# A change to a kernel

A Trainium2 kernel in raw Bass. Each change is traced through the code before it is run; then its result is given, and at the end why.

## The inputs

From the reference program:

~~~python
kernel_name = 'mk_adj_preln_d2_adj_512_28f7ba'
~~~

The reference program's inputs, by name, type and shape:

~~~text
x: float32 [128, 128, 512]
adj: float32 [128, 128]
L0_gnn_b: float32 [128]
L1_gnn_Wq: float32 [512, 512]
L1_gnn_bq: float32 [512]
L1_gnn_Wk: float32 [512, 512]
L1_gnn_bk: float32 [512]
L1_gnn_Wv: float32 [512, 512]
L1_gnn_bv: float32 [512]
~~~

## The kernel

This version passes the check below.

~~~python
from contextlib import ExitStack
import numpy as np
import concourse.bass as bass
from concourse import mybir
ALU = mybir.AluOpType
ACT = mybir.ActivationFunctionType
F32 = mybir.dt.float32
F16 = mybir.dt.float16
U32 = mybir.dt.uint32
AX = mybir.AxisListType
P = 128
H, HD = 8, 64
GROUP = 4
RING = 8
H_SCALE = 2.0 ** 11
W_SCALE = 2.0 ** 14
P_SCALE = 2.0 ** -21
BIAS_SHARE = 2.0 ** -8
EXP_BITS = 0x7F800000
UP_BITS = float((2 * 127 + 14) << 23)
PEAK_FLOOR = 2.0 ** -32
LOAD_AHEAD, MOMENTS_AHEAD, NORM_AHEAD, TURN_AHEAD, PREP_AHEAD, X1_AHEAD = 8, 6, 5, 5, 4, 1
ATTN_BEHIND, OUT_BEHIND, STORE_BEHIND = 5, 6, 7
DVE_RESTS = 3
def graph_layers(nc, x, adj, b0, wq, bq, wk, bk, wv, bv, out):
    B, N, D = x.shape
    assert N == P and D == H * HD and B % (2 * GROUP) == 0
    KC = D // P
    VW = HD + 1
    VP = HD + 2
    with ExitStack() as ctx:
        def sb(name, shape, dt=F32):
            return ctx.enter_context(nc.sbuf_tensor(name, shape, dt))
        def ps(name, shape, dt=F32):
            return ctx.enter_context(nc.psum_tensor(name, shape, dt))
        def sem(name):
            return ctx.enter_context(nc.semaphore(name))
        ident = sb("ident", [P, P])
        adj_sb = sb("adj_sb", [P, P])
        mask8 = sb("mask8", [P, P])
        adjT = sb("adjT", [P, 2, P], F16)
        w_raw = sb("w_raw", [P, 3, KC, D])
        w16 = sb("w16", [P, 3, 2, KC, D], F16)
        bqk = sb("bqk", [P, 2, KC])
        b0_col = sb("b0_col", [P, 1])
        bv_rows = sb("bv_rows", [P, D])
        peak = sb("peak", [P, 4])
        peak_all = sb("peak_all", [P, 4])
        pow2 = sb("pow2", [P, 4])
        up = sb("up", [P, 4])
        down = sb("down", [P, 4])
        undo = sb("undo", [P, 3])
        redo = sb("redo", [P, 2])
        score_scale = sb("score_scale", [P, 1])
        peak_floor = sb("peak_floor", [P, 4])
        bqk_peak = sb("bqk_peak", [P, 2])
        w_peak = sb("w_peak", [P, 4])
        bqk_up = sb("bqk_up", [P, 2, KC])
        minus_half = sb("minus_half", [P, 1])
        eps = sb("eps", [P, 1])
        plus_minus = sb("plus_minus", [P, 2])
        x_in = sb("x_in", [P, RING, D])
        xbv = sb("xbv", [P, D])
        x1 = sb("x1", [P, RING, D])
        y = sb("y", [P, 2, D])
        stats = sb("stats", [P, 2, 6])
        mean_var = sb("mean_var", [P, 2, 2])
        var_eps = sb("var_eps", [P, 2, 1])
        inv_std = sb("inv_std", [P, 2, 1])
        h_mul = sb("h_mul", [P, 2, 2])
        h_add = sb("h_add", [P, 2, 1])
        h32 = sb("h32", [P, 2, D])
        h16 = sb("h16", [P, 4, 2, D], F16)
        hT = sb("hT", [P, 2, 2, KC, GROUP, P], F16)
        a_max = sb("a_max", [P, RING, 1])
        c_col = sb("c_col", [P, RING, 1])
        qk32 = sb("qk32", [P, 2, GROUP * P])
        qkT = sb("qkT", [P, 2, 2, 2, KC, GROUP, P], F16)
        v16 = sb("v16", [P, 2, 2, GROUP, H, VP], F16)
        masked = sb("masked", [P, H, P])
        row_max = sb("row_max", [P, H])
        shifted = sb("shifted", [P, H, P])
        probs = sb("probs", [P, H, P])
        probs16 = sb("probs16", [P, 2, 2, H, P], F16)
        probsT = sb("probsT", [P, 2, 2, H, P], F16)
        inv_sum = sb("inv_sum", [P, 2, H // 2])
        out_scale = sb("out_scale", [P, 2, H // 2])
        attn = sb("attn", [P, 2, D])
        proj = ps("proj", [P, 4, 512])
        A_BANK, V_BANK = 2, 3
        sc = ps("sc", [P, 2, 512])
        o_ps = ps("o_ps", [P, 2, 512])
        FIRST_BANKS = (proj[:, A_BANK, :], proj[:, V_BANK, :], sc[:, 0, :], sc[:, 1, :])
        peak_rows = o_ps[:, 0, :].rearrange("p (i n) -> p i n", n=P)
        o_view = o_ps[:, :, 0:H // 2 * VW].rearrange("p t (h e) -> p t h e", e=VW)
        x_loaded = [sem(f"x_loaded{i}") for i in range(RING)]
        y_stored = [sem(f"y_stored{i}") for i in range(2)]
        adj_loaded, bias_loaded = sem("adj_loaded"), sem("bias_loaded")
        w_loaded = [sem(f"w_loaded{j}") for j in range(3)]
        ident_step, pool_const = sem("ident_step"), sem("pool_const")
        peak_done, peak_rows_ready, peak_all_done, scale_step, scale_done = (
            sem("peak_done"), sem("peak_rows_ready"), sem("peak_all_done"), sem("scale_step"), sem("scale_done"))
        floor_done = sem("floor_done")
        w_peak_done, down_done, undo_done, redo_done, bias_done, score_scale_done = (
            sem("w_peak_done"), sem("down_done"), sem("undo_done"), sem("redo_done"), sem("bias_done"), sem("score_scale_done"))
        mask_done, adjT_ready, heads_done, rests_done = sem("mask_done"), sem("adjT_ready"), sem("heads_done"), sem("rests_done")
        bn_done, mv_done, norm_step, norm_done = sem("bn_done"), sem("mv_done"), sem("norm_step"), sem("norm_done")
        h32_done, h_head_done, h_rest_done = sem("h32_done"), sem("h_head_done"), sem("h_rest_done")
        hT_done = [sem(f"hT_done{i}") for i in range(GROUP)]
        a_ready, a_evac = sem("a_ready"), sem("a_evac")
        qk_ready, qk_evac, qk_head_done, qk_rest_done = sem("qk_ready"), sem("qk_evac"), sem("qk_head_done"), sem("qk_rest_done")
        v_ready, v_head_done, v_evac = sem("v_ready"), sem("v_head_done"), sem("v_evac")
        s_ready, masked_done, max_done, shifted_done, probs_done = (
            sem("s_ready"), sem("masked_done"), sem("max_done"), sem("shifted_done"), sem("probs_done"))
        probs_head_done, probs_rest_done = sem("probs_head_done"), sem("probs_rest_done")
        probsT_done = [sem(f"probsT_done{i}") for i in range(2)]
        o_ready, inv_sum_done, out_scale_done, o_evac = sem("o_ready"), sem("inv_sum_done"), sem("out_scale_done"), sem("o_evac")
        c_done, xc_done, x1_done, y_done = sem("c_done"), sem("xc_done"), sem("x1_done"), sem("y_done")
        def wait(eng, s, count):
            if not isinstance(count, int) or count > 0:
                eng.wait_ge(s, count)
        def in_range(base, k):
            return not isinstance(base, int) or 0 <= base + k < B
        def qk_place(k, u, part):
            return qkT[:, k // GROUP % 2, part, u // KC, u % KC, :, :].rearrange("p g n -> p (g n)")
        MATRICES = (3, 0, 2, 1)
        TAIL = [(B, k) for k in range(-ATTN_BEHIND, 0)]
        pairs_of_banks = (sc, proj[:, 0:2, :])
        def wait_transposed(eng, base, k):
            eng.wait_ge(hT_done[k % GROUP], 4 * (base + k - k % GROUP) + 16)
        def slots(eng, slot, after_first=None):
            for k in range(RING):
                slot(0, k)
                if k == 0 and after_first:
                    after_first()
            with eng.Fori(RING, B - 2 * RING + 1, RING) as base:
                for k in range(RING):
                    slot(base, k)
            for k in range(RING):
                slot(B - RING, k)
        block = ctx.enter_context(nc.Block())
        @block.sync
        def _(sp):
            def load(base, k):
                if in_range(base, k):
                    wait(sp, x1_done, base + k - RING + 1)
                    sp.dma_start(x_in[:, k % RING, :], x[base + k, :, :]).then_inc(x_loaded[k % RING], 16)
            def store(base, k):
                if in_range(base, k):
                    sp.wait_ge(y_done, base + k + 1)
                    sp.dma_start(out[base + k, :, :], y[:, k % 2, :]).then_inc(y_stored[k % 2], 16)
            load(0, 0)
            sp.dma_start(adj_sb[:, :], adj).then_inc(adj_loaded, 16)
            for k in range(1, PREP_AHEAD):
                load(0, k)
            for j, w in ((0, wq), (2, wv), (1, wk)):
                sp.dma_start(w_raw[:, j, :, :], w.rearrange("(c p) n -> p c n", p=P)).then_inc(w_loaded[j], 16)
            for k in range(PREP_AHEAD, LOAD_AHEAD):
                load(0, k)
            def transpose(base, k):
                if in_range(base, k):
                    m = base + k
                    sp.wait_ge(h_rest_done, m + 1)
                    wait(sp, qk_ready, 2 * (m - m % GROUP - GROUP))
                    wait(sp, v_ready, m + 1 - 2 * GROUP)
                    sp.dma_start_transpose(
                        hT[:, k // GROUP % 2, :, :, k % GROUP, :].rearrange("p s c n -> p (s c) n"),
                        h16[:, k % 4, :, :].rearrange("p s n -> p (s n)")).then_inc(hT_done[k % GROUP], 16)
            def transpose_probs(base, k):
                if in_range(base, k):
                    sp.wait_ge(probs_rest_done, base + k + 1)
                    wait(sp, o_ready, base + k - 1)
                    sp.dma_start_transpose(probsT[:, k % 2, :, :, :].rearrange("p s h n -> p (s h) n"),
                                           probs16[:, k % 2, :, :, :].rearrange("p s h n -> p (s h n)")).then_inc(probsT_done[k % 2], 16)
            def slot(base, k):
                transpose_probs(base, k - ATTN_BEHIND)
                load(base, k + LOAD_AHEAD)
                transpose(base, k + TURN_AHEAD)
                store(base, k - STORE_BEHIND)
            for k in range(TURN_AHEAD):
                transpose(0, k)
            for k in range(B):
                slot(0, k)
            for k in range(-ATTN_BEHIND, 0):
                transpose_probs(B, k)
                store(B, k - 2)
            store(B, -2)
            store(B, -1)
            for k in range(2):
                sp.wait_ge(y_stored[k], 16 * (B // 2))
        @block.gpsimd
        def _(pool):
            pool.memset(ident[:, :], 0.0).then_inc(ident_step, 1)
            pool.memset(minus_half[:, :], -0.5).then_inc(pool_const, 1)
            pool.memset(eps[:, :], 1e-5).then_inc(pool_const, 1)
            pool.memset(plus_minus[:, 0:1], H_SCALE).then_inc(pool_const, 1)
            pool.memset(plus_minus[:, 1:2], -H_SCALE).then_inc(pool_const, 1)
            pool.memset(peak_floor[:, 2:4], PEAK_FLOOR).then_inc(floor_done, 1)
            pool.wait_ge(ident_step, 1)
            pool.affine_select(out=ident[:, :], in_=ident[:, :], compare_op=ALU.not_equal, fill=1.0, base=0,
                               pattern=[[-1, P]], channel_multiplier=1).then_inc(ident_step, 1)
            pool.wait_ge(pool_const, 4)
            def norm_scales(base, k):
                if in_range(base, k):
                    r = k % 2
                    m = base + k
                    pool.wait_ge(mv_done, m + 1)
                    pool.tensor_tensor(var_eps[:, r, :], mean_var[:, r, 1:2], eps[:, :], ALU.add).then_inc(norm_step, 1)
                    pool.wait_ge(norm_step, 3 * m + 1)
                    pool.tensor_tensor(inv_std[:, r, :], var_eps[:, r, :], minus_half[:, :],
                                       ALU.pow).then_inc(norm_step, 1)
                    pool.wait_ge(norm_step, 3 * m + 2)
                    wait(pool, h_head_done, m - 1)
                    wait(pool, h32_done, m - 1)
                    pool.tensor_tensor(h_mul[:, r, :], inv_std[:, r, :].to_broadcast([P, 2]), plus_minus[:, :],
                                       ALU.mult).then_inc(norm_step, 1)
                    pool.wait_ge(norm_step, 3 * m + 3)
                    pool.tensor_tensor(h_add[:, r, :], mean_var[:, r, 0:1], h_mul[:, r, 1:2],
                                       ALU.mult).then_inc(norm_done, 1)
            def rest(base, k):
                if in_range(base, k):
                    pool.wait_ge(h32_done, base + k + 1)
                    pool.wait_ge(h_head_done, base + k + 1)
                    if in_range(base, k - 4):
                        pool.wait_ge(a_ready, base + k - 3)
                        wait_transposed(pool, base, k - 4)
                    pool.tensor_tensor(h16[:, k % 4, 1, :], h32[:, k % 2, :], h16[:, k % 4, 0, :],
                                       ALU.subtract).then_inc(h_rest_done, 1)
            def finish(base, k):
                if in_range(base, k):
                    m = base + k
                    pool.wait_ge(o_evac, m + 1)
                    pool.wait_ge(x1_done, m + 1)
                    wait(pool, y_stored[k % 2], (m - k % 2) * 8)
                    pool.tensor_tensor(y[:, k % 2, :], attn[:, k % 2, :], x1[:, k % RING, :],
                                       ALU.add).then_inc(y_done, 1)
            def add_c(base, k):
                if in_range(base, k):
                    m = base + k
                    wait(pool, y_done, m - RING + 1)
                    wait(pool, x1_done, m)
                    pool.tensor_tensor(xbv[:, :], x_in[:, k % RING, :], bv_rows[:, :], ALU.add).then_inc(xc_done, 1)
                    pool.wait_ge(xc_done, m + 1)
                    pool.wait_ge(c_done, m + 1)
                    pool.tensor_tensor(x1[:, k % RING, :], xbv[:, :],
                                       c_col[:, k % RING, :].to_broadcast([P, D]), ALU.add).then_inc(x1_done, 1)
            def qk_rest(base, k, u):
                if in_range(base, k):
                    count = 2 * (base + k) + u % 2 + 1
                    pool.wait_ge(qk_evac, count)
                    pool.wait_ge(qk_head_done, count)
                    pool.tensor_tensor(qk_place(k, u, 1), qk32[:, u % 2, :], qk_place(k, u, 0),
                                       ALU.subtract).then_inc(qk_rest_done, 1)
            for k in range(PREP_AHEAD):
                norm_scales(0, k)
            pool.wait_ge(h_rest_done, DVE_RESTS)
            for k in range(DVE_RESTS, NORM_AHEAD):
                rest(0, k)
                norm_scales(0, k + 1)
            pool.wait_ge(bias_loaded, 64)
            for k in range(X1_AHEAD):
                add_c(0, k)
            assert (NORM_AHEAD, MOMENTS_AHEAD) == (5, 6)
            def slot(base, k):
                u = 2 * (k % GROUP)
                add_c(base, k + X1_AHEAD)
                rest(base, k + NORM_AHEAD)
                qk_rest(base, k, u)
                norm_scales(base, k + MOMENTS_AHEAD)
                qk_rest(base, k, u + 1)
                finish(base, k - OUT_BEHIND)
            slots(pool, slot)
            for k in range(-OUT_BEHIND, 0):
                finish(B, k)
        @block.scalar
        def _(act):
            def normalise(base, k):
                if in_range(base, k):
                    m = base + k
                    act.wait_ge(norm_done, m + 1)
                    wait(act, h_rest_done, m - 1)
                    if in_range(base, k - 4):
                        act.wait_ge(a_ready, m - 3)
                        wait_transposed(act, base, k - 4)
                    args = dict(scale=h_mul[:, k % 2, 0:1], bias=h_add[:, k % 2, :])
                    nc.scalar.activation(h32[:, k % 2, :], x_in[:, k % RING, :], ACT.Relu, **args).then_inc(h32_done, 1)
                    nc.scalar.activation(h16[:, k % 4, 0, :], x_in[:, k % RING, :], ACT.Relu, **args).then_inc(h_head_done, 1)
            def qk_out(base, k, u):
                if in_range(base, k):
                    count = 2 * (base + k) + u % 2 + 1
                    if isinstance(base, int) and base == 0 and k % GROUP % 2 == 0 and k < GROUP:
                        act.wait_ge(bias_done, u // KC + 1)
                    act.wait_ge(qk_ready, count)
                    place = proj[:, u % 2, :]
                    bias = bqk_up[:, u // KC, u % KC:u % KC + 1]
                    nc.scalar.activation(qk_place(k, u, 0), place, ACT.Identity, scale=P_SCALE, bias=bias).then_inc(qk_head_done, 1)
                    wait(act, qk_rest_done, count - 2)
                    nc.scalar.activation(qk32[:, u % 2, :], place, ACT.Identity, scale=P_SCALE, bias=bias).then_inc(qk_evac, 1)
            def v_head(base, k):
                if in_range(base, k):
                    act.wait_ge(v_ready, base + k + 1)
                    nc.scalar.activation(v16[:, 0, k // GROUP % 2, k % GROUP, :, 0:HD],
                                         proj[:, V_BANK, :].rearrange("p (h d) -> p h d", d=HD),
                                         ACT.Copy, scale=P_SCALE).then_inc(v_head_done, 1)
            def exps(base, k):
                if in_range(base, k):
                    m = base + k
                    act.wait_ge(shifted_done, m + 1)
                    wait(act, probsT_done[k % 2], (m - k % 2) * 8)
                    nc.scalar.activation(probs16[:, k % 2, 0, :, :], shifted[:, :, :], ACT.Exp, scale=HD ** -0.5).then_inc(probs_head_done, 1)
                    wait(act, probs_rest_done, m)
                    nc.scalar.activation(probs[:, :, :], shifted[:, :, :], ACT.Exp, scale=HD ** -0.5).then_inc(probs_done, 1)
            def c_of(base, k):
                if in_range(base, k):
                    m = base + k
                    if isinstance(base, int) and m == 0:
                        act.wait_ge(down_done, 1)
                    act.wait_ge(a_evac, m + 1)
                    wait(act, x1_done, m - RING + 1)
                    nc.scalar.activation(c_col[:, k % RING, :], a_max[:, k % RING, :], ACT.Relu, scale=down[:, 3:4],
                                         bias=b0_col[:, :]).then_inc(c_done, 1)
            def w_head(j, batch):
                act.wait_ge(scale_done, batch + 1)
                for c in range(KC):
                    nc.scalar.activation(w16[:, j, 0, c, :], w_raw[:, j, c, :], ACT.Identity, scale=up[:, j:j + 1]).then_inc(heads_done, 1)
            act.dma_start(b0_col[:, :], b0.rearrange("(p a) -> p a", a=1)).then_inc(bias_loaded, 16)
            act.dma_start(bqk[:, 0, :], bq.rearrange("(c p) -> p c", p=P), allow_slow_non_contiguous=True).then_inc(bias_loaded, 16)
            act.dma_start(bqk[:, 1, :], bk.rearrange("(c p) -> p c", p=P), allow_slow_non_contiguous=True).then_inc(bias_loaded, 16)
            act.dma_start(bv_rows[:, :], bv.partition_broadcast(P)).then_inc(bias_loaded, 16)
            normalise(0, 0)
            act.wait_ge(scale_done, 1)
            act.wait_ge(adjT_ready, 1)
            nc.scalar.activation(adjT[:, 0, :], proj[:, A_BANK, 0:P], ACT.Identity, scale=up[:, 3:4]).then_inc(heads_done, 1)
            for k in range(1, PREP_AHEAD):
                normalise(0, k)
            w_head(0, 1)
            normalise(0, 4)
            w_head(2, 2)
            act.wait_ge(bias_loaded, 64)
            for k in range(X1_AHEAD):
                c_of(0, k)
            def slot(base, k):
                u = 2 * (k % GROUP)
                v_head(base, k - 1)
                c_of(base, k + X1_AHEAD)
                normalise(base, k + NORM_AHEAD)
                qk_out(base, k, u)
                exps(base, k - ATTN_BEHIND)
                qk_out(base, k, u + 1)
            slots(act, slot, after_first=lambda: w_head(1, 3))
            v_head(B, -1)
            for graph in TAIL:
                exps(*graph)
        @block.vector
        def _(dve):
            def stats_of(base, k):
                if in_range(base, k):
                    m = base + k
                    dve.wait_ge(x_loaded[k % RING], 16 * 1 + (m - k % RING) * 2)
                    nc.vector.bn_stats(stats[:, k % 2, :], x_in[:, k % RING, :]).then_inc(bn_done, 1)
            def moments_wait(base, k):
                if in_range(base, k):
                    dve.wait_ge(bn_done, base + k + 1)
                    wait(dve, norm_done, base + k - 1)
            def moments_of(base, k):
                if in_range(base, k):
                    nc.vector.bn_aggr(mean_var[:, k % 2, :], stats[:, k % 2, :]).then_inc(mv_done, 1)
            def adjacency_out(base, k):
                if in_range(base, k):
                    m = base + k
                    dve.wait_ge(a_ready, m + 1)
                    wait(dve, c_done, m - RING + 1)
                    nc.vector.tensor_reduce(a_max[:, k % RING, :], proj[:, A_BANK, :], AX.X, ALU.max).then_inc(a_evac, 1)
            def v_rest(base, k):
                if in_range(base, k):
                    dve.wait_ge(v_head_done, base + k + 1)
                    nc.vector.scalar_tensor_tensor(
                        v16[:, 1, k // GROUP % 2, k % GROUP, :, 0:HD],
                        proj[:, V_BANK, :].rearrange("p (h d) -> p h d", d=HD), P_SCALE,
                        v16[:, 0, k // GROUP % 2, k % GROUP, :, 0:HD], ALU.mult, ALU.subtract).then_inc(v_evac, 1)
            def probs_rest(base, k):
                if in_range(base, k):
                    dve.wait_ge(probs_head_done, base + k + 1)
                    dve.wait_ge(probs_done, base + k + 1)
                    nc.vector.tensor_tensor(probs16[:, k % 2, 1, :, :], probs[:, :, :], probs16[:, k % 2, 0, :, :],
                                            ALU.subtract).then_inc(probs_rest_done, 1)
            def softmax_shift(base, k, banks=sc):
                if in_range(base, k):
                    m = base + k
                    wait(dve, shifted_done, m)
                    dve.wait_ge(s_ready, m + 1)
                    nc.vector.scalar_tensor_tensor(masked[:, :, :], banks[:, :, :].rearrange("p t (h n) -> p (t h) n", n=P),
                                                   score_scale[:, :], mask8[:, :].unsqueeze(1).to_broadcast([P, H, P]),
                                                   ALU.mult, ALU.add).then_inc(masked_done, 1)
                    dve.wait_ge(masked_done, m + 1)
                    nc.vector.tensor_reduce(row_max[:, :], masked[:, :, :], AX.X, ALU.max).then_inc(max_done, 1)
                    dve.wait_ge(max_done, m + 1)
                    wait(dve, probs_done, m)
                    nc.vector.tensor_tensor(shifted[:, :, :], masked[:, :, :],
                                            row_max[:, :].unsqueeze(2).to_broadcast([P, H, P]), ALU.subtract).then_inc(shifted_done, 1)
            def attention_out(base, k):
                if in_range(base, k):
                    m = base + k
                    dve.wait_ge(o_ready, m + 1)
                    nc.vector.reciprocal(inv_sum[:, :, :], o_view[:, :, :, HD]).then_inc(inv_sum_done, 1)
                    dve.wait_ge(inv_sum_done, m + 1)
                    nc.vector.tensor_scalar(out_scale[:, :, :], inv_sum[:, :, :], undo[:, 2:3], None,
                                            ALU.mult).then_inc(out_scale_done, 1)
                    dve.wait_ge(out_scale_done, m + 1)
                    wait(dve, y_done, m - 1)
                    nc.vector.tensor_tensor(attn[:, k % 2, :].rearrange("p (t h d) -> p t h d", t=2, d=HD),
                                            o_view[:, :, :, 0:HD],
                                            out_scale[:, :, :].unsqueeze(3).to_broadcast([P, 2, H // 2, HD]),
                                            ALU.mult).then_inc(o_evac, 1)
            def moments(k):
                stats_of(0, k)
                moments_wait(0, k)
                moments_of(0, k)
            def peak_of(j, parts):
                nc.vector.tensor_reduce(w_peak[:, j:j + 1], parts, AX.X, ALU.max, apply_absolute_value=True).then_inc(w_peak_done, 1)
            def floored(j, i):
                dve.wait_ge(w_peak_done, i + 1)
                nc.vector.scalar_tensor_tensor(peak[:, j:j + 1], peak_floor[:, j:j + 1], BIAS_SHARE, w_peak[:, j:j + 1],
                                               ALU.mult, ALU.max).then_inc(peak_done, 1)
            def w_peak_of(j, i):
                dve.wait_ge(w_loaded[j], 16)
                peak_of(j, w_raw[:, j, :, :].rearrange("p c n -> p (c n)"))
                floored(j, i)
            def scales_of(i):
                c = slice(MATRICES[i], MATRICES[i] + 1)
                dve.wait_ge(peak_rows_ready, i + 1)
                nc.vector.tensor_reduce(peak_all[:, c], peak_rows[:, i, :], AX.X, ALU.max).then_inc(peak_all_done, 1)
                dve.wait_ge(peak_all_done, i + 1)
                nc.vector.tensor_scalar(pow2[:, c].bitcast(U32), peak_all[:, c].bitcast(U32), EXP_BITS, None,
                                        ALU.bitwise_and).then_inc(scale_step, 1)
                dve.wait_ge(scale_step, i + 1)
                nc.vector.tensor_scalar(up[:, c].bitcast(U32), pow2[:, c].bitcast(U32), -1.0, UP_BITS,
                                        ALU.mult, ALU.add).then_inc(scale_done, 1)
                nc.vector.tensor_scalar(down[:, c], pow2[:, c], 1.0 / (W_SCALE * H_SCALE), None, ALU.mult).then_inc(down_done, 1)
            def projection_scales(j, i):
                dve.wait_ge(down_done, i + 1)
                nc.vector.tensor_scalar(undo[:, j:j + 1], down[:, j:j + 1], 1.0 / P_SCALE, None, ALU.mult).then_inc(undo_done, 1)
                if j < 2:
                    dve.wait_ge(scale_done, i + 1)
                    nc.vector.tensor_scalar(redo[:, j:j + 1], up[:, j:j + 1], H_SCALE * P_SCALE, None, ALU.mult).then_inc(redo_done, 1)
                    dve.wait_ge(redo_done, j + 1)
                    nc.vector.tensor_scalar(bqk_up[:, j, :], bqk[:, j, :], redo[:, j:j + 1], None, ALU.mult).then_inc(bias_done, 1)
            def w_rest(j, i):
                for c in range(KC):
                    dve.wait_ge(heads_done, 2 + KC * (i - 1) + c)
                    last = nc.vector.scalar_tensor_tensor(w16[:, j, 1, c, :], w_raw[:, j, c, :], up[:, j:j + 1],
                                                          w16[:, j, 0, c, :], ALU.mult, ALU.subtract)
                last.then_inc(rests_done, 1)
            def first_rest(k):
                dve.wait_ge(h32_done, k + 1)
                dve.wait_ge(h_head_done, k + 1)
                nc.vector.tensor_tensor(h16[:, k, 1, :], h32[:, k % 2, :], h16[:, k, 0, :], ALU.subtract).then_inc(h_rest_done, 1)
            def first_adjacency_out(k):
                dve.wait_ge(a_ready, k + 1)
                nc.vector.tensor_reduce(a_max[:, k, :], FIRST_BANKS[k], AX.X, ALU.max).then_inc(a_evac, 1)
            moments(0)
            dve.wait_ge(adj_loaded, 16)
            dve.wait_ge(floor_done, 1)
            peak_of(3, adj_sb[:, :])
            floored(3, 0)
            moments(1)
            scales_of(0)
            stats_of(0, 2)
            dve.wait_ge(scale_done, 1)
            dve.wait_ge(heads_done, 1)
            nc.vector.scalar_tensor_tensor(adjT[:, 1, :], proj[:, A_BANK, 0:P], up[:, 3:4], adjT[:, 0, :],
                                           ALU.mult, ALU.subtract).then_inc(rests_done, 1)
            moments_wait(0, 2)
            moments_of(0, 2)
            nc.vector.tensor_scalar(mask8[:, :], adj_sb[:, :], 0.0, -8e9, ALU.is_equal, ALU.mult).then_inc(mask_done, 1)
            nc.vector.memset(v16[:, 0, :, :, :, HD:VW].rearrange("p a g h e -> p (a g h) e"), 1.0).then_inc(mask_done, 1)
            moments(3)
            first_rest(0)
            dve.wait_ge(bias_loaded, 64)
            nc.vector.tensor_reduce(bqk_peak[:, :], bqk[:, :, :], AX.X, ALU.max, apply_absolute_value=True).then_inc(w_peak_done, 1)
            dve.wait_ge(w_peak_done, 2)
            nc.vector.tensor_scalar(peak_floor[:, 0:2], bqk_peak[:, :], PEAK_FLOOR, None, ALU.max).then_inc(floor_done, 1)
            first_rest(1)
            first_adjacency_out(0)
            first_rest(2)
            first_adjacency_out(1)
            dve.wait_ge(floor_done, 2)
            w_peak_of(0, 2)
            first_adjacency_out(2)
            scales_of(1)
            projection_scales(0, 1)
            w_rest(0, 1)
            moments(4)
            w_peak_of(2, 3)
            first_adjacency_out(3)
            scales_of(2)
            projection_scales(2, 2)
            w_rest(2, 2)
            w_peak_of(1, 4)
            moments(5)
            scales_of(3)
            projection_scales(1, 3)
            dve.wait_ge(mask_done, 2)
            dve.wait_ge(undo_done, 3)
            def k_rest():
                w_rest(1, 3)
                nc.vector.tensor_tensor(score_scale[:, :], undo[:, 0:1], undo[:, 1:2], ALU.mult).then_inc(score_scale_done, 1)
                dve.wait_ge(score_scale_done, 1)
            def slot(base, k):
                softmax_shift(base, k - ATTN_BEHIND)
                v_rest(base, k - 1)
                stats_of(base, k + MOMENTS_AHEAD)
                moments_wait(base, k + MOMENTS_AHEAD)
                probs_rest(base, k - ATTN_BEHIND)
                adjacency_out(base, k + PREP_AHEAD)
                moments_of(base, k + MOMENTS_AHEAD)
                attention_out(base, k - OUT_BEHIND)
            slots(dve, slot, after_first=k_rest)
            v_rest(B, -1)
            softmax_shift(*TAIL[0], pairs_of_banks[0])
            for i, (base, k) in enumerate(TAIL):
                if i + 1 < len(TAIL):
                    softmax_shift(*TAIL[i + 1], pairs_of_banks[(i + 1) % 2])
                probs_rest(base, k)
                attention_out(base, k - 1)
            attention_out(*TAIL[-1])
        @block.tensor
        def _(pe):
            PAIRS = ((0, 0), (0, 1), (1, 0))
            def adjacency(base, k):
                if in_range(base, k):
                    pe.wait_ge(h_rest_done, base + k + 1)
                    wait(pe, a_evac, base + k)
                    for i, (s, t) in enumerate(PAIRS):
                        last = nc.tensor.matmul(proj[:, A_BANK, :], adjT[:, s, :], h16[:, k % 4, t, :],
                                                start=(i == 0), stop=(i == 2))
                    last.then_inc(a_ready, 1)
            def qk_chunk(base, k, u):
                if in_range(base, k):
                    if u == 0:
                        for i in range(GROUP):
                            wait_transposed(pe, base, k + i)
                    if isinstance(base, int) and base == 0 and k < GROUP:
                        pe.wait_ge(rests_done, 2 if u < KC else 4)
                    wait(pe, qk_evac, 2 * (base + k) - 1 + u % 2)
                    j, col = u // KC, u % KC
                    for c in range(KC):
                        for i, (s, t) in enumerate(PAIRS):
                            last = nc.tensor.matmul(proj[:, u % 2, :], w16[:, j, s, c, col * P:(col + 1) * P],
                                                    hT[:, k // GROUP % 2, t, c, :, :].rearrange("p g n -> p (g n)"),
                                                    start=(c == 0 and i == 0), stop=(c == KC - 1 and i == 2))
                    last.then_inc(qk_ready, 1)
            def v_rows(base, k):
                if in_range(base, k):
                    if isinstance(base, int) and base + k == 0:
                        pe.wait_ge(rests_done, 3)
                    wait(pe, v_evac, base + k)
                    for c in range(KC):
                        for i, (s, t) in enumerate(PAIRS):
                            last = nc.tensor.matmul(proj[:, V_BANK, :], hT[:, k // GROUP % 2, s, c, k % GROUP, :],
                                                    w16[:, 2, t, c, :], start=(c == 0 and i == 0),
                                                    stop=(c == KC - 1 and i == 2))
                    last.then_inc(v_ready, 1)
            def scores(base, k, banks=sc):
                if in_range(base, k):
                    m = base + k
                    pe.wait_ge(qk_rest_done, 2 * (m - k % GROUP + GROUP))
                    if banks is sc:
                        wait(pe, masked_done, m)
                    for c in range(KC):
                        for i, (s, t) in enumerate(PAIRS):
                            for half in range(2):
                                rows = slice(half * HD, half * HD + HD)
                                last = nc.tensor.matmul(banks[:, half, c * P:(c + 1) * P],
                                                        qkT[rows, k // GROUP % 2, s, 0, c, k % GROUP, :],
                                                        qkT[rows, k // GROUP % 2, t, 1, c, k % GROUP, :],
                                                        start=(i == 0), stop=(i == 2))
                    last.then_inc(s_ready, 1)
            def probs_times_v(base, k):
                if in_range(base, k):
                    m = base + k
                    pe.wait_ge(probsT_done[k % 2], (m - k % 2) * 8 + 16)
                    pe.wait_ge(v_evac, m + 1)
                    wait(pe, o_evac, m)
                    for h in range(H):
                        for i, (s, t) in enumerate(PAIRS):
                            w = HD if t else VW
                            last = nc.tensor.matmul(o_view[:, h // 4, h % 4, 0:w], probsT[:, k % 2, s, h % 2 * 4 + h // 2, :],
                                                    v16[:, t, k // GROUP % 2, k % GROUP, h, 0:w],
                                                    start=(i == 0), stop=(i == 2))
                    last.then_inc(o_ready, 1)
            def peak_to_rows(i):
                c = MATRICES[i]
                pe.wait_ge(peak_done, i + 1)
                nc.tensor.matmul(peak_rows[:, i, :], peak[:, c:c + 1].to_broadcast([P, P]), ident[:, :],
                                 start=True, stop=True).then_inc(peak_rows_ready, 1)
            def first_adjacency(k):
                pe.wait_ge(h_rest_done, k + 1)
                for i, (s, t) in enumerate(PAIRS):
                    last = nc.tensor.matmul(FIRST_BANKS[k], adjT[:, s, :], h16[:, k, t, :],
                                            start=(i == 0), stop=(i == 2))
                last.then_inc(a_ready, 1)
            pe.wait_ge(ident_step, 2)
            pe.wait_ge(adj_loaded, 16)
            nc.tensor.transpose(proj[:, A_BANK, 0:P], adj_sb[:, :], ident[:, :]).then_inc(adjT_ready, 1)
            peak_to_rows(0)
            pe.wait_ge(rests_done, 1)
            first_adjacency(0)
            first_adjacency(1)
            first_adjacency(2)
            peak_to_rows(1)
            first_adjacency(3)
            def slot(base, k):
                u = 2 * (k % GROUP)
                scores(base, k - ATTN_BEHIND)
                qk_chunk(base, k, u)
                if isinstance(base, int) and base + k == 0:
                    peak_to_rows(2)
                qk_chunk(base, k, u + 1)
                probs_times_v(base, k - OUT_BEHIND)
                adjacency(base, k + PREP_AHEAD)
                v_rows(base, k)
            slots(pe, slot, after_first=lambda: peak_to_rows(3))
            scores(*TAIL[0])
            pe.wait_ge(qk_evac, 2 * B)
            scores(*TAIL[1], pairs_of_banks[1])
            probs_times_v(B, -OUT_BEHIND)
            for i, (base, k) in enumerate(TAIL):
                if i + 2 < len(TAIL):
                    pe.wait_ge(masked_done, base + k + 1)
                    scores(*TAIL[i + 2], pairs_of_banks[i % 2])
                probs_times_v(base, k)
_INS = ["x", "adj", "L0_gnn_b", "L1_gnn_Wq", "L1_gnn_bq", "L1_gnn_Wk", "L1_gnn_bk", "L1_gnn_Wv", "L1_gnn_bv"]
def kernel(**inputs):
    import concourse.bacc as _bacc
    from concourse.bass_utils import run_bass_kernel_spmd as _run
    nc = _bacc.Bacc("TRN2", target_bir_lowering=False, num_devices=1)
    arrays, args = {}, []
    for name in _INS:
        a = np.ascontiguousarray(inputs[name])
        arrays[f"in_{name}"] = a
        args.append(nc.dram_tensor(f"in_{name}", a.shape, mybir.dt.from_np(a.dtype), kind="ExternalInput").ap())
    out = nc.dram_tensor("out_x", inputs["x"].shape, F32, kind="ExternalOutput").ap()
    graph_layers(nc, *args, out)
    r = _run(nc, [arrays], core_ids=[0])
    return r.results[0]["out_x"]
~~~

## The check

Each version is built for the chip and then run in the instruction-level simulator with its race detector on. The run must end, and the outputs must be finite and agree with the reference within bounds. A version can fail by a data race, a semaphore race, a deadlock, NaN or inf, wrong values, a read of memory that it has not written, or a refusal by the build. The simulator fills memory that was never written with NaN and refuses most reads of bytes that still belong to an earlier tile.

## Change 1, to the kernel above

~~~diff
--- before.py
+++ after.py
@@ -19,8 +19,9 @@
 EXP_BITS = 0x7F800000
 UP_BITS = float((2 * 127 + 14) << 23)
 PEAK_FLOOR = 2.0 ** -32
-LOAD_AHEAD, MOMENTS_AHEAD, NORM_AHEAD, TURN_AHEAD, PREP_AHEAD, X1_AHEAD = 8, 6, 5, 5, 4, 1
+LOAD_AHEAD, MOMENTS_AHEAD, NORM_AHEAD, TURN_AHEAD, PREP_AHEAD, AMAX_AHEAD = 8, 6, 5, 5, 4, 3
 ATTN_BEHIND, OUT_BEHIND, STORE_BEHIND = 5, 6, 7
+V_BEHIND, Y_BEHIND = 1, 7
 DVE_RESTS = 3
 def graph_layers(nc, x, adj, b0, wq, bq, wk, bk, wv, bv, out):
     B, N, D = x.shape
@@ -85,7 +86,6 @@
         probsT = sb("probsT", [P, 2, 2, H, P], F16)
         inv_sum = sb("inv_sum", [P, 2, H // 2])
         out_scale = sb("out_scale", [P, 2, H // 2])
-        attn = sb("attn", [P, 2, D])
         proj = ps("proj", [P, 4, 512])
         A_BANK, V_BANK = 2, 3
         sc = ps("sc", [P, 2, 512])
@@ -114,8 +114,8 @@
             sem("s_ready"), sem("masked_done"), sem("max_done"), sem("shifted_done"), sem("probs_done"))
         probs_head_done, probs_rest_done = sem("probs_head_done"), sem("probs_rest_done")
         probsT_done = [sem(f"probsT_done{i}") for i in range(2)]
-        o_ready, inv_sum_done, out_scale_done, o_evac = sem("o_ready"), sem("inv_sum_done"), sem("out_scale_done"), sem("o_evac")
-        c_done, xc_done, x1_done, y_done = sem("c_done"), sem("xc_done"), sem("x1_done"), sem("y_done")
+        o_ready, inv_sum_done, out_scale_done, y_done = sem("o_ready"), sem("inv_sum_done"), sem("out_scale_done"), sem("y_done")
+        c_done, xc_done, x1_done = sem("c_done"), sem("xc_done"), sem("x1_done")
         def wait(eng, s, count):
             if not isinstance(count, int) or count > 0:
                 eng.wait_ge(s, count)
@@ -125,7 +125,7 @@
             return qkT[:, k // GROUP % 2, part, u // KC, u % KC, :, :].rearrange("p g n -> p (g n)")
         MATRICES = (3, 0, 2, 1)
         TAIL = [(B, k) for k in range(-ATTN_BEHIND, 0)]
-        pairs_of_banks = (sc, proj[:, 0:2, :])
+        TAIL_BANKS = (sc, proj[:, 0:2, :], proj[:, 2:4, :])
         def wait_transposed(eng, base, k):
             eng.wait_ge(hT_done[k % GROUP], 4 * (base + k - k % GROUP) + 16)
         def slots(eng, slot, after_first=None):
@@ -173,10 +173,10 @@
                     sp.dma_start_transpose(probsT[:, k % 2, :, :, :].rearrange("p s h n -> p (s h) n"),
                                            probs16[:, k % 2, :, :, :].rearrange("p s h n -> p (s h n)")).then_inc(probsT_done[k % 2], 16)
             def slot(base, k):
-                transpose_probs(base, k - ATTN_BEHIND)
                 load(base, k + LOAD_AHEAD)
                 transpose(base, k + TURN_AHEAD)
                 store(base, k - STORE_BEHIND)
+                transpose_probs(base, k - ATTN_BEHIND)
             for k in range(TURN_AHEAD):
                 transpose(0, k)
             for k in range(B):
@@ -226,14 +226,6 @@
                         wait_transposed(pool, base, k - 4)
                     pool.tensor_tensor(h16[:, k % 4, 1, :], h32[:, k % 2, :], h16[:, k % 4, 0, :],
                                        ALU.subtract).then_inc(h_rest_done, 1)
-            def finish(base, k):
-                if in_range(base, k):
-                    m = base + k
-                    pool.wait_ge(o_evac, m + 1)
-                    pool.wait_ge(x1_done, m + 1)
-                    wait(pool, y_stored[k % 2], (m - k % 2) * 8)
-                    pool.tensor_tensor(y[:, k % 2, :], attn[:, k % 2, :], x1[:, k % RING, :],
-                                       ALU.add).then_inc(y_done, 1)
             def add_c(base, k):
                 if in_range(base, k):
                     m = base + k
@@ -251,6 +243,12 @@
                     pool.wait_ge(qk_head_done, count)
                     pool.tensor_tensor(qk_place(k, u, 1), qk32[:, u % 2, :], qk_place(k, u, 0),
                                        ALU.subtract).then_inc(qk_rest_done, 1)
+            def probs_rest(base, k):
+                if in_range(base, k):
+                    pool.wait_ge(probs_head_done, base + k + 1)
+                    pool.wait_ge(probs_done, base + k + 1)
+                    pool.tensor_tensor(probs16[:, k % 2, 1, :, :], probs[:, :, :], probs16[:, k % 2, 0, :, :],
+                                       ALU.subtract).then_inc(probs_rest_done, 1)
             for k in range(PREP_AHEAD):
                 norm_scales(0, k)
             pool.wait_ge(h_rest_done, DVE_RESTS)
@@ -258,20 +256,17 @@
                 rest(0, k)
                 norm_scales(0, k + 1)
             pool.wait_ge(bias_loaded, 64)
-            for k in range(X1_AHEAD):
-                add_c(0, k)
             assert (NORM_AHEAD, MOMENTS_AHEAD) == (5, 6)
             def slot(base, k):
                 u = 2 * (k % GROUP)
-                add_c(base, k + X1_AHEAD)
+                add_c(base, k)
                 rest(base, k + NORM_AHEAD)
                 qk_rest(base, k, u)
                 norm_scales(base, k + MOMENTS_AHEAD)
                 qk_rest(base, k, u + 1)
-                finish(base, k - OUT_BEHIND)
             slots(pool, slot)
-            for k in range(-OUT_BEHIND, 0):
-                finish(B, k)
+            for graph in TAIL:
+                probs_rest(*graph)
         @block.scalar
         def _(act):
             def normalise(base, k):
@@ -337,12 +332,10 @@
             normalise(0, 4)
             w_head(2, 2)
             act.wait_ge(bias_loaded, 64)
-            for k in range(X1_AHEAD):
-                c_of(0, k)
             def slot(base, k):
                 u = 2 * (k % GROUP)
                 v_head(base, k - 1)
-                c_of(base, k + X1_AHEAD)
+                c_of(base, k)
                 normalise(base, k + NORM_AHEAD)
                 qk_out(base, k, u)
                 exps(base, k - ATTN_BEHIND)
@@ -370,7 +363,8 @@
                     m = base + k
                     dve.wait_ge(a_ready, m + 1)
                     wait(dve, c_done, m - RING + 1)
-                    nc.vector.tensor_reduce(a_max[:, k % RING, :], proj[:, A_BANK, :], AX.X, ALU.max).then_inc(a_evac, 1)
+                    rows = FIRST_BANKS[k] if isinstance(base, int) and m < PREP_AHEAD else proj[:, A_BANK, :]
+                    nc.vector.tensor_reduce(a_max[:, k % RING, :], rows, AX.X, ALU.max).then_inc(a_evac, 1)
             def v_rest(base, k):
                 if in_range(base, k):
                     dve.wait_ge(v_head_done, base + k + 1)
@@ -407,11 +401,14 @@
                     nc.vector.tensor_scalar(out_scale[:, :, :], inv_sum[:, :, :], undo[:, 2:3], None,
                                             ALU.mult).then_inc(out_scale_done, 1)
                     dve.wait_ge(out_scale_done, m + 1)
-                    wait(dve, y_done, m - 1)
-                    nc.vector.tensor_tensor(attn[:, k % 2, :].rearrange("p (t h d) -> p t h d", t=2, d=HD),
-                                            o_view[:, :, :, 0:HD],
-                                            out_scale[:, :, :].unsqueeze(3).to_broadcast([P, 2, H // 2, HD]),
-                                            ALU.mult).then_inc(o_evac, 1)
+                    dve.wait_ge(x1_done, m + 1)
+                    wait(dve, y_stored[k % 2], (m - k % 2) * 8)
+                    for h in range(H):
+                        cols = slice(h * HD, h * HD + HD)
+                        last = nc.vector.scalar_tensor_tensor(y[:, k % 2, cols], o_view[:, h // 4, h % 4, 0:HD],
+                                                              out_scale[:, h // 4, h % 4:h % 4 + 1],
+                                                              x1[:, k % RING, cols], ALU.mult, ALU.add)
+                    last.then_inc(y_done, 1)
             def moments(k):
                 stats_of(0, k)
                 moments_wait(0, k)
@@ -455,9 +452,6 @@
                 dve.wait_ge(h32_done, k + 1)
                 dve.wait_ge(h_head_done, k + 1)
                 nc.vector.tensor_tensor(h16[:, k, 1, :], h32[:, k % 2, :], h16[:, k, 0, :], ALU.subtract).then_inc(h_rest_done, 1)
-            def first_adjacency_out(k):
-                dve.wait_ge(a_ready, k + 1)
-                nc.vector.tensor_reduce(a_max[:, k, :], FIRST_BANKS[k], AX.X, ALU.max).then_inc(a_evac, 1)
             moments(0)
             dve.wait_ge(adj_loaded, 16)
             dve.wait_ge(floor_done, 1)
@@ -481,18 +475,17 @@
             dve.wait_ge(w_peak_done, 2)
             nc.vector.tensor_scalar(peak_floor[:, 0:2], bqk_peak[:, :], PEAK_FLOOR, None, ALU.max).then_inc(floor_done, 1)
             first_rest(1)
-            first_adjacency_out(0)
+            adjacency_out(0, 0)
             first_rest(2)
-            first_adjacency_out(1)
+            adjacency_out(0, 1)
             dve.wait_ge(floor_done, 2)
             w_peak_of(0, 2)
-            first_adjacency_out(2)
+            adjacency_out(0, 2)
             scales_of(1)
             projection_scales(0, 1)
             w_rest(0, 1)
             moments(4)
             w_peak_of(2, 3)
-            first_adjacency_out(3)
             scales_of(2)
             projection_scales(2, 2)
             w_rest(2, 2)
@@ -508,22 +501,20 @@
                 dve.wait_ge(score_scale_done, 1)
             def slot(base, k):
                 softmax_shift(base, k - ATTN_BEHIND)
-                v_rest(base, k - 1)
+                adjacency_out(base, k + AMAX_AHEAD)
+                v_rest(base, k - V_BEHIND)
                 stats_of(base, k + MOMENTS_AHEAD)
+                attention_out(base, k - Y_BEHIND)
                 moments_wait(base, k + MOMENTS_AHEAD)
+                moments_of(base, k + MOMENTS_AHEAD)
                 probs_rest(base, k - ATTN_BEHIND)
-                adjacency_out(base, k + PREP_AHEAD)
-                moments_of(base, k + MOMENTS_AHEAD)
-                attention_out(base, k - OUT_BEHIND)
             slots(dve, slot, after_first=k_rest)
-            v_rest(B, -1)
-            softmax_shift(*TAIL[0], pairs_of_banks[0])
-            for i, (base, k) in enumerate(TAIL):
-                if i + 1 < len(TAIL):
-                    softmax_shift(*TAIL[i + 1], pairs_of_banks[(i + 1) % 2])
-                probs_rest(base, k)
-                attention_out(base, k - 1)
-            attention_out(*TAIL[-1])
+            v_rest(B, -V_BEHIND)
+            for i, graph in enumerate(TAIL):
+                softmax_shift(*graph, TAIL_BANKS[i % 3])
+                attention_out(B, graph[1] - Y_BEHIND + ATTN_BEHIND)
+            for k in range(-Y_BEHIND + ATTN_BEHIND, 0):
+                attention_out(B, k)
         @block.tensor
         def _(pe):
             PAIRS = ((0, 0), (0, 1), (1, 0))
@@ -581,7 +572,7 @@
                     m = base + k
                     pe.wait_ge(probsT_done[k % 2], (m - k % 2) * 8 + 16)
                     pe.wait_ge(v_evac, m + 1)
-                    wait(pe, o_evac, m)
+                    wait(pe, y_done, m)
                     for h in range(H):
                         for i, (s, t) in enumerate(PAIRS):
                             w = HD if t else VW
@@ -617,18 +608,20 @@
                 if isinstance(base, int) and base + k == 0:
                     peak_to_rows(2)
                 qk_chunk(base, k, u + 1)
-                probs_times_v(base, k - OUT_BEHIND)
                 adjacency(base, k + PREP_AHEAD)
                 v_rows(base, k)
+                probs_times_v(base, k - OUT_BEHIND)
             slots(pe, slot, after_first=lambda: peak_to_rows(3))
             scores(*TAIL[0])
             pe.wait_ge(qk_evac, 2 * B)
-            scores(*TAIL[1], pairs_of_banks[1])
+            scores(*TAIL[1], TAIL_BANKS[1])
+            pe.wait_ge(v_evac, B)
+            scores(*TAIL[2], TAIL_BANKS[2])
             probs_times_v(B, -OUT_BEHIND)
             for i, (base, k) in enumerate(TAIL):
-                if i + 2 < len(TAIL):
+                if i + 3 < len(TAIL):
                     pe.wait_ge(masked_done, base + k + 1)
-                    scores(*TAIL[i + 2], pairs_of_banks[i % 2])
+                    scores(*TAIL[i + 3], TAIL_BANKS[i % 3])
                 probs_times_v(base, k)
 _INS = ["x", "adj", "L0_gnn_b", "L1_gnn_Wq", "L1_gnn_bq", "L1_gnn_Wk", "L1_gnn_bk", "L1_gnn_Wv", "L1_gnn_bv"]
 def kernel(**inputs):
~~~

### Trace

1. Hunks in order.
- Constants: `X1_AHEAD` goes; `AMAX_AHEAD = 3`, `V_BEHIND = 1`, `Y_BEHIND = 7` arrive.
- `attn` (SBUF) and `o_evac` (semaphore) go; `y_done` moves to the other declaration line.
- `TAIL_BANKS` has three pairs: `sc`, proj 0-1, proj 2-3.
- SP slot: `transpose_probs` moves last.
- Pool: `finish` goes, a Pool `probs_rest` arrives for `TAIL`, and `add_c` runs at `k` with no prologue call.
- Act: `c_of` runs at `k`, with no prologue call.
- DVE: `adjacency_out` picks `FIRST_BANKS[k]` for m < 4; `attention_out` writes `y` with eight `scalar_tensor_tensor` and increments `y_done`; `first_adjacency_out` goes; three prologue calls `adjacency_out(0, 0..2)` remain and the fourth is dropped; slot and tail are reordered.
- PE: `probs_times_v` waits on `y_done` and moves to the slot's end; the tail runs three scores ahead.

2. Names. `X1_AHEAD` was used in the Pool and Act prologues and in both slots; all four uses are replaced or removed. `o_evac` was used in `finish`, in `attention_out` and in `probs_times_v`; all are gone. `attn` has no remaining user. No name is left undefined.

3. New DVE operands. `o_view[:, h // 4, h % 4, 0:HD]` is one PSUM tensor input, `x1[:, k % RING, cols]` is SBUF, and `out_scale[..., h % 4:h % 4 + 1]` is a [P, 1] pointer scalar. The Trainium skill's PSUM page allows one tensor input from PSUM, and this has exactly one. The output `y` is fp32 SBUF, [P, 64]. All start at partition 0. Legal.

4. Ordering of `y`. Graph m waits `y_stored[k % 2]` at (m - k % 2) * 8. For m = 2 this is 16, the store of graph 0; for m = 3 it is 16 on the other semaphore. Only the eighth instruction increments `y_done`. Can the increment come before the first seven finish? VectorE is a strict FIFO with a flush between ops, so the last completion follows the others. `x1` is covered by `dve.wait_ge(x1_done, m + 1)`. Its reuse is covered by `wait(pool, y_done, m - RING + 1)`: for m = 8 that is 1, graph 0 finished.

5. `probs_rest_done` has two incrementing engines now. DVE covers graphs up to B-6 in the slots, Pool covers B-5 to B-1. Pool at B-5 waits `probs_done` >= B-4, and Act's `exps` for B-5 waited `probs_rest_done` >= B-5 before that activation. So the DVE increments are all in before Pool's first. Ordered.

6. First banks. `FIRST_BANKS` is A_BANK, V_BANK, sc 0, sc 1. `first_adjacency(3)` fills sc 1. Its reader is `adjacency_out` with m = 3. Calls with m = 0, 1, 2 stand in the DVE prologue. The m = 3 call now comes only from `adjacency_out(base, k + AMAX_AHEAD)` in `slot(0, 0)`: base is the int 0 and m = 3 < 4, so it picks `FIRST_BANKS[3]`, the right bank. What waits for that fourth `a_evac`, and when?

7. PE, by hand. The prologue is: transpose, `peak_to_rows(0)`, `first_adjacency(0..2)`, `peak_to_rows(1)`, `first_adjacency(3)`. None of these waits on `a_evac`. Then comes PE `slot(0, 0)`:
- `scores(0, -5)`: out of range.
- `qk_chunk(0, 0, 0)`: waits `hT_done` and `rests_done` >= 2.
- `peak_to_rows(2)`: raises `peak_rows_ready` to 3.
- `qk_chunk(0, 0, 1)`.
- `adjacency(0, 4)`: `pe.wait_ge(h_rest_done, 5)`, then `wait(pe, a_evac, base + k)`, that is `a_evac` >= 4.
- `v_rows(0, 0)`: waits `rests_done` >= 3.
- `probs_times_v(0, -6)`: out of range.

Only after this slot does `after_first` issue `peak_to_rows(3)`, which is the fourth increment of `peak_rows_ready`.

8. DVE, by hand. Prologue increments of `a_evac`: `adjacency_out(0, 0)`, `(0, 1)`, `(0, 2)`, total 3. The diff deletes `first_adjacency_out(3)`, which stood after `w_peak_of(2, 3)`. The prologue continues:
- `scales_of(2)`: waits `peak_rows_ready` >= 3, supplied by PE slot 0 before its adjacency.
- `projection_scales(2, 2)`, `w_rest(2, 2)`, `w_peak_of(1, 4)`, `moments(5)`.
- `scales_of(3)`: `dve.wait_ge(peak_rows_ready, i + 1)`, that is >= 4.
- `projection_scales(1, 3)`, and only then `slots(dve, slot, ...)`, whose first trip holds `adjacency_out(0, 3)`.

9. Joining the two. DVE stands at `peak_rows_ready` >= 4 with `a_evac` = 3. The fourth `peak_rows_ready` comes from `peak_to_rows(3)`, behind PE's `a_evac` >= 4. The fourth `a_evac` comes from DVE slot 0, behind `scales_of(3)`. Could another engine increment either one? `a_evac` is incremented only in `adjacency_out`, and `peak_rows_ready` only in `peak_to_rows`. Both engines' sequencers reach their waits in program order, so neither can pass. This is a cycle of two with no way out, independent of timing.

10. Is the cycle really new? With the old `first_adjacency_out(3)` in the prologue, `a_evac` reached 4 before `scales_of(2)`. Then PE passed `adjacency(0, 4)`, met `rests_done` >= 3 through `w_rest(2, 2)`, issued `peak_to_rows(3)`, and DVE passed `scales_of(3)`. The dropped line was what broke the cycle.

11. Does something fail earlier? Up to that point only prologue work and part of slot 0 have run. Act slot 0's `c_of(0, 0)` waits `a_evac` >= 1 and `down_done` >= 1, both met. Pool's `add_c(0, 0)` waits `c_done` >= 1 and uses `bv_rows` after `bias_loaded` 64. DVE reads of A_BANK, V_BANK and sc 0 follow `a_ready` 1, 2, 3, and PE's next write in those banks is behind `a_evac` 4. `first_adjacency(3)` writes sc 1, a different bank from the sc 0 that DVE may be reading. No race shows there.

12. Tail, briefly. `scores(*TAIL[2], TAIL_BANKS[2])` takes A_BANK and V_BANK. `v_evac` >= B covers the V reader. The last A reader, graph B-1, is evacuated in DVE slot B-4, before DVE's `v_rest` of B-1 on the same in-order queue. The bank is free. `TAIL_BANKS[0]` is reused for index 3 after `masked_done` >= B-4. This is sound but never reached.

13. Weighing. The operands, `y` ordering, `probs_rest_done` handover and tail banks all hold. The one fault is certain on every schedule: PE waits `a_evac` >= 4 in slot 0 while DVE waits `peak_rows_ready` >= 4 before its first slot. The forecast is that the run stops with both engines waiting, and with Act, Pool and SP starving behind them.

Verdict before the run: it deadlocks (chance of passing: 2 in 100).

### Result

The version deadlocked.

~~~text
DeadlockException: Deadlock detected!
simulate(): machine quiescent with 54 timeline(s) still parked — deadlock:
  core 0 I-1532: parked on SemWait { wait: SyncWait { sync_type: semaphore, id: 134, ant_name: Some("mv_done"), wait_mode: sem_ge_imm, wait_value: Some(7), wait_reg: None }, receive_overhead_ns: 35 }
  core 0 I-2319: parked on SemWait { wait: SyncWait { sync_type: semaphore, id: 121, ant_name: Some("scale_done"), wait_mode: sem_ge_imm, wait_value: Some(4), wait_reg: None }, receive_overhead_ns: 8 }
  core 0 I-3095: parked on SemWait { wait: SyncWait { sync_type: semaphore, id: 118, ant_name: Some("peak_rows_ready"), wait_mode: sem_ge_imm, wait_value: Some(4), wait_reg: None }, receive_overhead_ns: 7 }
[cut]
~~~

## Trying a fix

Step 9 found this cycle. `peak_rows_ready` 4 is `scales_of(3)`; `scale_done` 4 is `w_head(1, 3)` and `mv_done` 7 is `norm_scales(0, 6)`, both starved behind it. The rest is cut. Issuing `peak_to_rows(3)` before `adjacency(0, 4)` keeps `AMAX_AHEAD` at 3.

~~~diff
--- before.py
+++ after.py
@@ -609,8 +609,10 @@
                     peak_to_rows(2)
                 qk_chunk(base, k, u + 1)
+                if isinstance(base, int) and base + k == 0:
+                    peak_to_rows(3)
                 adjacency(base, k + PREP_AHEAD)
                 v_rows(base, k)
                 probs_times_v(base, k - OUT_BEHIND)
-            slots(pe, slot, after_first=lambda: peak_to_rows(3))
+            slots(pe, slot)
             scores(*TAIL[0])
             pe.wait_ge(qk_evac, 2 * B)
~~~

`peak_to_rows(3)` needs only `peak_done` 4, which `w_peak_of(1, 4)` supplies without a fourth `a_evac`. DVE then passes `scales_of(3)`, enters slot 0 and raises `a_evac` to 4. Its peak bank was last read by `scales_of(2)`, before that `peak_done`. Slot and tail waits, recounted, point to earlier work. The remaining risk is a fault in the reordered attention or tail, which the first run never reached. Chance of passing: 88 in 100.

The patched version passed the check.

The run confirms that the cycle is gone and that the loop and tail end with right values; nothing was run on a chip. The patch cures the fault. It gives up no part of the change, and no overlap that `AMAX_AHEAD = 3` left: `adjacency(0, 4)` already had to wait for DVE's slot 0, which follows `w_peak_of(1, 4)`. The removed call and the added one move `peak_to_rows(3)` and were tested together. The code shows another place to mend: a fourth call in DVE's prologue ahead of `scales_of(3)`, not repeated in slot 0, would also break this cycle.

## Why change 1 failed

The deciding rule comes from the code: each engine meets its waits in program order, so two engines that each hold the other's missing increment behind their own wait cannot move. Before the change `first_adjacency_out(3)` stood in DVE's prologue ahead of `scales_of(3)`, so PE's first slot never depended on DVE's. A chip would hang too; the Trainium skill's page on debugging hangs names unsatisfiable semaphore waits as a cause.

The trace in hindsight. The forecast was right. Step 9 decided it; steps 7 and 8 supply the counts, and step 10 names the dropped line that had broken the cycle. The message shows the DVE half, and PE's half rests on the code. The first run does not test the handover of `probs_rest_done` in step 5 or the tail banks in step 12, since it never got there; the patched version keeps both and passed.

To carry over. When a prologue call is moved into the first slot of a pipelined loop, recount the semaphore it raises against every other engine's first slot, and check that nothing between the old place and the new one waits on work that those engines issue only behind a wait for that semaphore's moved increment.
